# A change to a kernel

A Trainium2 kernel in raw Bass. Each change is traced through the code before it is run; then its result is given, and at the end why.

## The inputs

From the reference program:

~~~python
kernel_name = 'mk_gps_d2_gnn_r32_1f4eb2'
~~~

The reference program's inputs, by name, type and shape:

~~~text
x: float32 [3125, 256]
src: int32 [50000]
dst: int32 [50000]
edge_attr_2: float32 [50000, 2]
edge_attr_64: float32 [50000, 64]
L0_gnn_Wl1: float32 [256, 256]
L0_gnn_Wr1: float32 [256, 256]
L0_gnn_We1: float32 [2, 256]
L0_gnn_att1: float32 [256]
L0_gnn_b1: float32 [256]
L0_gnn_g1: float32 [256]
L0_gnn_beta1: float32 [256]
L0_gnn_a1: float32 []
L0_gnn_Wl2: float32 [256, 256]
L0_gnn_Wr2: float32 [256, 256]
L0_gnn_We2: float32 [2, 256]
L0_gnn_att2: float32 [256]
L0_gnn_b2: float32 [256]
L0_gnn_g2: float32 [256]
L0_gnn_beta2: float32 [256]
L0_gnn_a2: float32 []
L0_mix_Wq: float32 [4, 256, 256]
L0_mix_Wk: float32 [4, 256, 256]
L0_mix_Wv: float32 [4, 256, 256]
L0_mix_Wo: float32 [4, 256, 256]
L0_mix_bo: float32 [4, 256]
L0_mix_ln1_g: float32 [4, 256]
L0_mix_ln1_b: float32 [4, 256]
L0_mix_W1: float32 [4, 256, 1024]
L0_mix_b1: float32 [4, 1024]
L0_mix_W2: float32 [4, 1024, 256]
L0_mix_b2: float32 [4, 256]
L0_mix_ln2_g: float32 [4, 256]
L0_mix_ln2_b: float32 [4, 256]
L0_ffn_gate_w: float32 [256, 16]
L0_ffn_gate_b: float32 [16]
L0_ffn_w1: float32 [16, 256, 512]
L0_ffn_b1: float32 [16, 512]
L0_ffn_w2: float32 [16, 512, 256]
L0_ffn_b2: float32 [16, 256]
L0_ffn_gamma: float32 [256]
L0_ffn_beta: float32 [256]
L1_gnn_W_fc: float32 [256, 256]
L1_gnn_W_e: float32 [64, 256]
L1_gnn_attn_h: float32 [8, 32]
L1_gnn_attn_e: float32 [8, 32]
L1_gnn_attn_t: float32 [8, 32]
L1_gnn_bias: float32 [8, 32]
L1_mix_W_qkv: float32 [256, 768]
L1_mix_b_qkv: float32 [768]
L1_mix_W_out: float32 [256, 256]
L1_mix_b_out: float32 [256]
L1_ffn_gate_w: float32 [256, 8]
L1_ffn_gate_b: float32 [8]
L1_ffn_w1: float32 [8, 256, 1024]
L1_ffn_b1: float32 [8, 1024]
L1_ffn_w2: float32 [8, 1024, 256]
L1_ffn_b2: float32 [8, 256]
~~~

## The kernel

This version passes the check below. Parts that the changes do not touch are left out, as marked.

~~~python
from contextlib import ExitStack, contextmanager
import numpy as np
import concourse.bass as bass
from concourse import mybir
F32 = mybir.dt.float32
I32 = mybir.dt.int32
ALU = mybir.AluOpType
ACT = mybir.ActivationFunctionType
AX = mybir.AxisListType
N, D, E = 3125, 256, 50000
P = 125
NT = N // P
ET = E // P
ER = 100
EB = ET // ER
G = 16
S = 432
NG = S // G
RB = 3
# ... lines 20 to 25 left out
    def __init__(self, stage, sem, rep, total, credit=0):
        self.stage, self.sem, self.rep, self.total, self.credit = stage, sem, rep, total + credit, credit
    def begin(self, eng):
        eng.sem_inc(self.sem, self.credit)
    def at(self, value):
        value = value + self.credit
        return value if self.rep is None else self.rep * self.total + value
# ... lines 33 to 40 left out
    for sem in Stage.used:
# ... lines 42 to 59 left out
class Stage:
# ... lines 61 to 69 left out
    def ps(self, name, shape):
        n = int(np.prod(shape[1:]))
        whole = self.ctx.enter_context(self.nc.psum_tensor(f"{self.name}_{name}", [128, -(-n // 512) * 512], F32))
        flat = whole[0:shape[0], 0:n]
        return flat if len(shape) == 2 else flat.rearrange("p (a b) -> p a b", a=shape[1])
    def sem(self, name, total=0, credit=0):
        sem = self.nc.alloc_semaphore(f"{self.name}_{name}")
# ... lines 77 to 90 left out
def row_bcast(ap, parts):
# ... lines 92 to 96 left out
    return ap.broadcast_to([parts, n])
def tiles_of(ap):
    return ap.rearrange("(t p) f -> p t f", p=P)
def constants(nc, c):
    with Stage(nc, "cst") as st:
        it = st.sb("iota", [128, 512], I32)
# ... lines 103 to 106 left out
        with st.block() as block:
            @block.gpsimd
            def _(pool):
# ... lines 110 to 113 left out
                nc.gpsimd.iota(pt[:], [[0, 1]], base=0, channel_multiplier=1)
                nc.gpsimd.iota(it[:], [[1, 512]], base=0, channel_multiplier=0).then_inc(ready.sem, 1)
            @block.vector
            def _(dve):
# ... lines 118 to 125 left out
                nc.vector.tensor_copy(c.iota[:], it[:])
                nc.vector.tensor_copy(c.part[:], pt[:])
# ... lines 128 to 165 left out
def transpose_tiles(nc, name, c, src, dst_t, gcol=None, bcol=None, rep=None):
    bufs = 4
    with Stage(nc, name, rep) as st:
        pt = [[st.ps(f"pt{j}_{k}", [128, P]) for k in range(bufs)] for j in range(2)]
# ... lines 170 to 199 left out
def project(nc, name, c, h_t, w_parts, sinks, rep=None, ones=None):
    nw = len(w_parts)
    with Stage(nc, name, rep) as st:
        ps = [[st.ps(f"ps{j}_{w}", [P, w_parts[w].shape[2]]) for w in range(nw)] for j in range(2)]
        done = st.sem("done", NT)
        taken = st.sem("taken", NT)
        with st.block() as block:
            @block.tensor
            def _(pe):
                for t in range(NT):
                    if t >= 2:
                        pe.wait_ge(taken.sem, taken.at(t - 1))
                    for w in range(nw):
                        for kc in range(2):
                            last = nc.tensor.matmul(ps[t % 2][w][:], h_t[:, kc, t * P:(t + 1) * P], w_parts[w][:, kc, :], start=(kc == 0), stop=(kc == 1))
                    last.then_inc(done.sem, 1)
            @block.scalar
            def _(act):
                for t in range(NT):
                    act.wait_ge(done.sem, done.at(t + 1))
                    for w in range(nw):
                        last = nc.scalar.activation(sinks[w][:, t, 0:w_parts[w].shape[2]], ps[t % 2][w][:], ACT.Copy)
# ... lines 222 to 226 left out
def experts(nc, name, c, h_t, acc, w1, b1, w2, b2, gate, n_e, f, func, e0=None, rep=None):
    fc = f // 128
    nb = 2 if n_e > 1 else 1
    with Stage(nc, name, rep) as st:
# ... lines 231 to 236 left out
        psu = [[st.ps(f"psu{j}_{b}", [128, 4, P]) for b in range(fc // 4)] for j in range(2)]
        psy = [st.ps(f"psy{j}", [P, D]) for j in range(2)]
# ... lines 239 to 246 left out
        with st.block() as block:
            @block.sync
            def _(sp):
                for count in (act_done, down, added):
                    count.begin(sp)
                def load(e, b):
# ... lines 253 to 256 left out
                    sp.dma_start(b2s[:, b], b2[one].broadcast_to([P, D])).then_inc(loaded[b].sem, 16)
# ... lines 258 to 323 left out
def schedule(nc, c, src, dst, ea2, pick, pen):
    with Stage(nc, "sch") as st:
# ... lines 326 to 351 left out
        rowp = st.ps("rowp", [1, ET])
        colp = st.ps("colp", [ER, EB])
        sp_ = [st.ps(f"sp{j}", [P, S]) for j in range(6)]
# ... lines 355 to 362 left out
        with st.block() as block:
            @block.sync
            def _(sp):
# ... lines 366 to 375 left out
                sp.dma_start(c.xs.rearrange("(t p) f -> p t f", p=P), zeros[:].unsqueeze(1).broadcast_to([P, n, D])).then_inc(cleared.sem, 16)
# ... lines 377 to 379 left out
            def _(dve):
# ... lines 381 to 383 left out
                for b in range(EB):
                    last = nc.vector.tensor_scalar_add(tilec[:, b:b + 1], c.part[0:ER, 0:1], float(b * ER + 1))
                ch(last)
                ch(nc.vector.tensor_scalar(thr[:], c.iota[0:ER, 0:NT - 1], 1.0, float(P), ALU.add, ALU.mult))
# ... lines 388 to 394 left out
                ch(nc.vector.tensor_tensor(same[:, 0, :, 1:P], d[:, :, 1:P], d[:, :, 0:P - 1], ALU.is_equal))
# ... lines 396 to 405 left out
                ch(nc.vector.tensor_copy(cntrow[:], rowp[:]))
# ... lines 407 to 409 left out
                ch(nc.vector.tensor_copy(endc[:], colp[:]))
                ch(nc.vector.tensor_tensor(startc[:], endc[:], cnt[:], ALU.subtract))
                ch(nc.vector.tensor_tensor(goff[:], lohi[:, 0], startc[:], ALU.subtract))
                ch(nc.vector.tensor_copy(goffb[:], goff[:].unsqueeze(2).broadcast_to([ER, EB, P])))
                for b in range(EB):
                    ch(nc.vector.tensor_scalar(lt[:], c.iota[0:ER, 0:S], endc[:, b:b + 1], None, ALU.is_lt))
                    ch(nc.vector.scalar_tensor_tensor(out=pick[:, b], in0=c.iota[0:ER, 0:S], scalar=startc[:, b:b + 1], in1=lt[:],
# ... lines 417 to 419 left out
                ch(nc.vector.tensor_tensor(ntf[:], sp_[0][:], c.iota[0:P, 0:S], ALU.add))
# ... lines 421 to 439 left out
                ch(nc.vector.tensor_tensor(link[:, 1:S], first[:, 1:S], final[:, 0:S - 1], ALU.is_equal))
                ch(nc.vector.tensor_tensor(steps[:, 3, 1:S], steps[:, 1, 1:S], steps[:, 1, 0:S - 1], ALU.is_gt))
                ch(nc.vector.tensor_tensor(link[:, 1:S], link[:, 1:S], steps[:, 3, 1:S], ALU.mult))
                ch(nc.vector.tensor_tensor(single, first, final, ALU.is_equal))
# ... lines 444 to 451 left out
            def _(pe):
                pe.wait_ge(cnt_ready.sem, cnt_ready.at(1))
                for b in range(EB):
                    last = nc.tensor.matmul(rowp[0:1, b * ER:(b + 1) * ER], cnt[:, b:b + 1], c.ident[0:ER, 0:ER], start=True, stop=True)
                last.then_inc(row_ready.sem, 1)
                pe.wait_ge(end_ready.sem, end_ready.at(1))
                for b in range(EB):
                    last = nc.tensor.matmul(colp[:, b:b + 1], endrow[0:1, b * ER:(b + 1) * ER], c.ones[0:1, 0:1], start=True, stop=True)
# ... lines 460 to 473 left out
def step_rows(nc, c, pen):
    CH = 4
    SC = S // CH
    with Stage(nc, "sr") as st:
        out = st.sb("out", [SC, 7, CH, P])
        tp = [st.ps(f"tp{a}", [SC, CH, P]) for a in range(5)]
# ... lines 480 to 484 left out
        with st.block() as block:
# ... lines 486 to 497 left out
            def _(dve):
# ... lines 499 to 501 left out
                for j, edge in ((2, 0), (3, P - 1)):
                    for q in range(CH):
                        last = nc.vector.tensor_scalar(out[:, j, q, :], out[:, 4, q, :], out[:, 4, q, edge:edge + 1], None, ALU.is_equal)
# ... lines 505 to 517 left out
def edge_terms(nc, c, pick):
    GT = 8
    PT = GT // 2
    with Stage(nc, "ee") as st:
# ... lines 522 to 529 left out
        pt = [st.ps(f"pt{j}", [128, PT, P]) for j in range(2)]
        pe8 = [st.ps(f"pe{j}", [2 * HEADS, PT * P]) for j in range(2)]
        psp = [st.ps(f"psp{j}", [P, S]) for j in range(2)]
# ... lines 533 to 577 left out
                pe.wait_ge(w_ready.sem, w_ready.at(1))
                with pe.Fori(0, groups // 2) as i:
                    for j in range(2):
                        pe.wait_ge(rl[j].sem, rl[j].at(i * 16 + 16))
                        pe.wait_ge(rt_ready.sem, rt_ready.at(i * 2))
                        apart(pe, order)
                        for k in range(PT):
                            last = nc.tensor.transpose(pt[j][:, k, :], raw[:, j, 2 * k:2 * k + 2, :].rearrange("p a f -> p (a f)"), c.ident[0:P, 0:P])
                        last.then_inc(turned.sem, 1)
                    for j in range(2):
                        pe.wait_ge(rt_ready.sem, rt_ready.at(i * 2 + j + 1))
                        pe.wait_ge(ev_ready.sem, ev_ready.at(i * 2))
                        apart(pe, order)
                        nc.tensor.matmul(pe8[j][:], w16[:], rt[:, j].rearrange("p k e -> p (k e)"), start=True, stop=True).then_inc(mult.sem, 1)
            @block.scalar
            def _(act):
                ee_view = c.ee_dram.rearrange("h (g k o e) -> o h g k e", k=PT, o=2, e=P)
                with act.Fori(0, groups // 2) as i:
                    for j in range(2):
                        act.wait_ge(mult.sem, mult.at(i * 2 + j + 1))
                        act.wait_ge(stored[j].sem, stored[j].at(i * 32))
                        nc.scalar.activation(ev[:, j], pe8[j][:], ACT.Copy).then_inc(ev_ready.sem, 1)
                        act.wait_ge(ev_ready.sem, ev_ready.at(i * 2 + j + 1))
                        for o in range(2):
                            act.dma_start(ee_view[o][:, bass.ds(i * 2 + j, 1)].rearrange("h g k e -> h (g k) e"),
                                          ev[o * HEADS:(o + 1) * HEADS, j].rearrange("h (k e) -> h k e", k=PT)).then_inc(stored[j].sem, 16)
                for j in range(2):
                    act.wait_ge(stored[j].sem, stored[j].at(groups // 2 * 32))
                apart(act, order)
        with st.block() as block:
            eeh = c.ee_dram.rearrange("h (b r p) -> h r b p", b=EB, r=ER)
            @block.sync
            def _(sp):
                for h in range(HEADS):
                    sp.wait_ge(spread.sem, spread.at(h))
                    sp.dma_start(eet[:], eeh[h]).then_inc(back.sem, 16)
            @block.tensor
            def _(pe):
                for h in range(HEADS):
                    pe.wait_ge(back.sem, back.at(16 * (h + 1)))
                    if h >= 2:
                        pe.wait_ge(ev_ready.sem, ev_ready.at(groups + h - 1))
                    for b in range(EB):
                        last = nc.tensor.matmul(psp[h % 2][:], eet[:, b, :], pick[:, b, :], start=(b == 0), stop=(b == EB - 1))
                    last.then_inc(spread.sem, 1)
            @block.scalar
            def _(act):
                for h in range(HEADS):
                    act.wait_ge(spread.sem, spread.at(h + 1))
                    nc.scalar.activation(c.ee[:, :, h], psp[h % 2][:], ACT.Copy).then_inc(ev_ready.sem, 1)
def messages(nc, name, call, c, table, heads, dst_rows, edge_lin, att, acc, marks, ee):
    one = heads == 1
    dr = D // heads
    W = heads * (dr + 1)
    TW = table.shape[1]
    AW = TW if one else W
    K1 = P + 2 if one else P
    R = G * heads
    PAIRS = G // 2
    QS = G // 4
    with Stage(nc, name) as st:
        rows = st.sb("rows", [P, RB, G, TW])
        cur = st.sb("cur", [P, RB, G], I32)
        oh = st.sb("oh", [P, RB, G, P])
        oht = st.sb("oht", [K1, RB, G * P])
        pens = st.sb("pens", [R, RB, 4, P])
        hid = st.sb("hid", [P, G, D]) if one else None
        lgr = st.sb("lgr", [P, RB, G]) if one else None
        lin_e = st.sb("lin_e", [P, S]) if one else None
        lg = st.sb("lg", [P, R])
        run = st.sb("run", [R, 3, P])
        ends = st.sb("ends", [R, 2])
        cin = st.sb("cin", [R, 2])
        ends_row = st.sb("ends_row", [1, 2, heads, G + 1])
        carry = st.sb("carry", [1, 2, heads, G + 1])
        gates = None if one else st.sb("gates", [1, 2, heads, G + 1])
        cin_row = st.sb("cin_row", [1, 2, heads, G])
        arg = st.sb("arg", [P, R])
        ex = st.sb("ex", [P, RB, R])
        delta = st.sb("delta", [1, heads])
# ... lines 658 to 667 stand in the diff
        landed = [[Count(st, c.landed[q][k], call, 64 * (NG // RB)) for k in range(4)] for q in range(RB)]
        hots_landed = [st.sem(f"hots_landed{q}") for q in range(RB)]
        pens_landed = [st.sem(f"pens_landed{q}") for q in range(RB)]
        oh_ready = st.sem("oh_ready")
        oht_ready = st.sem("oht_ready")
        z_ready = st.sem("z_ready")
        z_used = st.sem("z_used", credit=3)
        lg_ready = st.sem("lg_ready")
        lg_turned = st.sem("lg_turned")
        ends_ready = st.sem("ends_ready")
        ends_turned = st.sem("ends_turned")
        cin_ready = st.sem("cin_ready")
        cin_turned = st.sem("cin_turned")
        run_ready = st.sem("run_ready")
        run_turned = st.sem("run_turned")
        arg_ready = st.sem("arg_ready")
        ex_ready = st.sem("ex_ready")
        facp_ready = st.sem("facp_ready")
        fac_ready = st.sem("fac_ready", credit=1)
        scaled = st.sem("scaled")
        summed = st.sem("summed")
        combined = st.sem("combined", credit=3)
        hots_in = 32 if one else 16
        loops = (NG - 3) // RB
        def at_steps(g, n=G):
            return bass.ds(g * G, n)
        def pair_bank(u, p):
            return (u * PAIRS + p) % 3
        def sum_bank(u, k):
            return (u * G + k) % 3
        assert (NG - 3) % RB == 0 and (RB * PAIRS) % 3 == 0 and (RB * G) % 3 == 0
        with st.block() as block:
            @block.gpsimd
            def _(pool):
                def gather(g, u, i, first):
                    q = u % RB
                    pool.wait_ge(slot_ready.sem, slot_ready.at(g + 1))
                    pool.sem_inc(issued.sem, 1)
                    for b in range(4):
                        if not first:
                            pool.wait_ge(summed.sem, summed.at((g - RB) * G + (b + 1) * QS))
                            pool.sem_inc(issued.sem, 1)
                        for k in range(b * QS, (b + 1) * QS):
                            nc.gpsimd.indirect_dma_start(out=rows[:, q, k, :], out_offset=None, in_=table,
                                                         in_offset=bass.IndirectOffsetOnAxis(ap=cur[:, q, k:k + 1], axis=0)).then_inc(landed[q][b].sem, 16)
                for g in range(RB):
                    gather(g, g, 0, True)
                with pool.Fori(0, NG // RB - 1) as i:
                    for u in range(RB, 2 * RB):
                        gather(i * RB + u, u, i, False)
            @block.sync
            def _(sp):
                def load(g, u, first):
                    q = u % RB
                    if not first:
                        sp.wait_ge(z_ready.sem, z_ready.at((g - RB + 1) * (PAIRS if one else 1)))
                        sp.wait_ge(run_ready.sem, run_ready.at(g - RB + 1))
                    sp.dma_start(oht[0:P, q], c.rel_d[bass.ds(g, 1)].broadcast_to([P, G * P])).then_inc(hots_landed[q].sem, 16)
                    if one:
                        sp.dma_start(oht[P:P + 2, q], c.ea_d[:, bass.ds(g, 1)].rearrange("j a n -> j (a n)")).then_inc(hots_landed[q].sem, 16)
                    for h in range(heads):
                        sp.dma_start(pens[h * G:(h + 1) * G, q].rearrange("r a p -> r (a p)"), c.pen_d[at_steps(g)]).then_inc(pens_landed[q].sem, 16)
                for count in (z_used, combined, fac_ready):
                    count.begin(sp)
                for g in range(RB):
                    load(g, g, True)
                with sp.Fori(0, NG // RB - 1) as i:
                    for u in range(RB, 2 * RB):
                        load(i * RB + u, u, False)
            @block.vector
            def _(dve):
                ch = Chain(dve, order)
                def take_sources(g, u):
# ... lines 741 to 749 stand in the diff
                        dve.wait_ge(z_ready.sem, z_ready.at(g * PAIRS + k // 2 + 1))
                    last = nc.vector.scalar_tensor_tensor(out=hid[:, k, :], in0=zp[:, pair_bank(u, k // 2), (k % 2) * D:(k % 2 + 1) * D], scalar=0.0, in1=att[:],
                                                          op0=ALU.max, op1=ALU.mult, accum_out=lgr[:, u % RB, k:k + 1])
                    if k % 2 == 1:
                        last.then_inc(z_used.sem, 1)
                def logits(g, u, lap):
                    if one:
                        dve.wait_ge(z_used.sem, z_used.at((g + 1) * PAIRS))
                        ch(nc.vector.tensor_tensor(lgr[:, u % RB], lgr[:, u % RB], rows[:, u % RB, :, W], ALU.add))
                        nc.vector.tensor_tensor(lg[:], lgr[:, u % RB], lin_e[:, at_steps(g)], ALU.add).then_inc(lg_ready.sem, 1)
                    else:
                        l3 = lg[:].rearrange("p (h k) -> p k h", h=heads)
                        z3 = zp[:, u % 3, 0:R].rearrange("p (k h) -> p k h", h=heads)
                        for b in range(4):
                            dve.wait_ge(landed[u % RB][b].sem, landed[u % RB][b].at(lap * 64 + 64))
                        apart(dve, order)
                        dve.wait_ge(z_ready.sem, z_ready.at(g + 1))
                        ch(nc.vector.tensor_tensor(l3, z3, rows[:, u % RB, :, W:], ALU.add))
                        dve.sem_inc(z_used.sem, 1)
                        ch(nc.vector.tensor_tensor(l3, l3, ee[:, at_steps(g), :], ALU.add))
                        nc.vector.scalar_tensor_tensor(out=lg[:], in0=lg[:], scalar=SLOPE, in1=lg[:], op0=ALU.mult, op1=ALU.max).then_inc(lg_ready.sem, 1)
                def own_maxima(g, u, lap):
                    dve.wait_ge(pens_landed[u % RB].sem, pens_landed[u % RB].at(lap * 16 * heads + 16 * heads))
                    dve.wait_ge(lg_turned.sem, lg_turned.at(g + 1))
                    nc.vector.tensor_tensor_scan(run[:, 0, :], pens[:, u % RB, 0, :], lgp, -BIG, ALU.add, ALU.max)
                    ch(nc.vector.tensor_tensor_scan(run[:, 1, ::-1], pens[:, u % RB, 1, ::-1], lgp[:, ::-1], -BIG, ALU.add, ALU.max))
                    nc.vector.tensor_copy(ends[:, 0:1], run[:, 0, P - 1:P])
                    nc.vector.tensor_copy(ends[:, 1:2], run[:, 1, 0:1]).then_inc(ends_ready.sem, 1)
                    ch(nc.vector.tensor_tensor(run[:, 2, :], run[:, 0, :], run[:, 1, :], ALU.max))
                def carries(g):
                    flat = lambda a: a.rearrange("p h k -> p (h k)")
                    if not one:
                        nc.vector.tensor_copy(gates[:, 0], c.gf[:, bass.ds(g, 1), :].broadcast_to([1, heads, G + 1]))
                        nc.vector.tensor_copy(gates[:, 1], c.gb[:, bass.ds(g, 1), :].broadcast_to([1, heads, G + 1]))
                    nc.vector.tensor_copy(ends_row[:, 0, :, 0], carry[:, 0, :, G])
                    dve.wait_ge(ends_turned.sem, ends_turned.at(g + 1))
                    nc.vector.tensor_copy(ends_row[:, 0, :, 1:G + 1], rowp[:, 0:R].rearrange("p (h k) -> p h k", h=heads))
                    ch(nc.vector.tensor_copy(ends_row[:, 1, :, 0:G], rowp[:, R:2 * R].rearrange("p (h k) -> p h k", h=heads)))
                    gf = c.gf[:, bass.ds(g, 1), :].rearrange("p a k -> p (a k)") if one else flat(gates[:, 0])
                    gb = c.gb[:, bass.ds(g, 1), :].rearrange("p a k -> p (a k)") if one else flat(gates[:, 1])
                    nc.vector.tensor_tensor_scan(flat(carry[:, 0]), gf, flat(ends_row[:, 0]), -BIG, ALU.add, ALU.max)
                    ch(nc.vector.tensor_tensor_scan(flat(carry[:, 1])[:, ::-1], gb, flat(ends_row[:, 1])[:, ::-1], -BIG, ALU.add, ALU.max))
                    nc.vector.tensor_tensor(cin_row[:, 0], carry[:, 0, :, 0:G], c.gl[:, at_steps(g)].unsqueeze(1).broadcast_to([1, heads, G]), ALU.add)
                    nc.vector.tensor_tensor(cin_row[:, 1], carry[:, 1, :, 1:G + 1], c.gl[:, bass.ds(g * G + 1, G)].unsqueeze(1).broadcast_to([1, heads, G]), ALU.add).then_inc(cin_ready.sem, 1)
                def maxima(g, u):
                    dve.wait_ge(cin_turned.sem, cin_turned.at(g + 1))
                    ch(nc.vector.tensor_copy(cin[:], colp))
                    for j in range(2):
                        last = nc.vector.scalar_tensor_tensor(out=run[:, 2, :], in0=pens[:, u % RB, 2 + j, :], scalar=cin[:, j:j + 1], in1=run[:, 2, :], op0=ALU.add, op1=ALU.max)
                        if j == 0:
                            ch(last)
                    last.then_inc(run_ready.sem, 1)
                def arguments(g, u):
                    dve.wait_ge(run_turned.sem, run_turned.at(g + 1))
                    nc.vector.tensor_tensor(arg[:], lg[:], runt, ALU.subtract)
                    if one:
                        nc.vector.tensor_tensor(rows[:, u % RB, :, W], runt, c.last[:, at_steps(g)], ALU.mult)
                        if marks:
                            nc.vector.tensor_copy(rows[:, u % RB, :, W + 2:W + 4], c.eas[:, at_steps(g), :])
                    ch(nc.vector.tensor_tensor(delta[:], carry[:, 0, :, 0], runt[0:1, :].rearrange("p (h k) -> p h k", h=heads)[:, :, 0], ALU.subtract))
                    nc.vector.tensor_scalar(delta[:], delta[:], c.link[:, bass.ds(g * G, 1)], None, ALU.mult).then_inc(arg_ready.sem, 1)
                def scale(g, u, b):
                    if b == 0:
                        dve.wait_ge(ex_ready.sem, ex_ready.at(g + 1))
                    r4 = rows[:, u % RB, b * QS:(b + 1) * QS, 0:W].rearrange("p k (h f) -> p k h f", h=heads)
                    e3 = ex[:, u % RB].rearrange("p (h k) -> p k h", h=heads)[:, b * QS:(b + 1) * QS, :]
                    nc.vector.tensor_tensor(r4, r4, e3.unsqueeze(3).broadcast_to([P, QS, heads, dr + 1]), ALU.mult).then_inc(scaled.sem, QS)
                def node_tiles(g, half):
                    return load_row(nc, mybir.EngineType.DVE, c.nt_row[0:1, bass.ds(g * G + half * (G // 2), G // 2)], NT)
                def rescale(g, u, nt):
                    dve.wait_ge(fac_ready.sem, fac_ready.at(g + 1))
                    dve.wait_ge(combined.sem, combined.at(g * G))
                    if one:
                        a_t = acc[:, bass.ds(nt, 1), 0:W].rearrange("p a f -> p (a f)")
                        ch(nc.vector.tensor_scalar(a_t, a_t, fac[:, u % RB, 0:1], None, ALU.mult))
                    else:
                        a_t = acc[:, bass.ds(nt, 1), :].rearrange("p a (h f) -> p (a h) f", h=heads)
                        ch(nc.vector.tensor_tensor(a_t, a_t, fac[:, u % RB].unsqueeze(2).broadcast_to([P, heads, dr + 1]), ALU.mult))
                def combine(g, u, k, nt):
                    a_t = acc[:, bass.ds(nt, 1), :].rearrange("p a f -> p (a f)")
                    dve.wait_ge(combined.sem, combined.at(g * G + k))
                    dve.wait_ge(summed.sem, summed.at(g * G + k + 1))
                    nc.vector.tensor_tensor(a_t, a_t, agp[:, sum_bank(u, k), 0:AW], ALU.add).then_inc(combined.sem, 1)
                def body(j, u, i, first=False, final=False, spare=True):
                    nts = None
                    for k in range(G):
                        if not first and k % (G // 2) == 0:
                            nts = node_tiles(j - 1, k // (G // 2))
                        if not first and k == 0:
                            rescale(j - 1, u - 1, nts[0])
                        if one and not final:
                            relu(j + 1, u + 1, k)
                        if not first:
                            combine(j - 1, u - 1, k, nts[k % (G // 2)])
                        if k == 1:
                            own_maxima(j, u, i + u // RB)
                        if k == 3:
                            carries(j)
                        if k == 5:
                            maxima(j, u)
                        if k == 8:
                            arguments(j, u)
                        if k == 9 and not final and spare:
                            node_hots(j + 2, u + 2, i + (u + 2) // RB)
                            take_sources(j + RB, u)
                        if k == 11 and not final:
                            edge_hots(j + 1, u + 1)
                        if not one and k in (12, 13, 14, 15):
# ... lines 858 to 863 stand in the diff
                node_hots(1, 1, 0)
                edge_hots(0, 0)
                ch(nc.vector.memset(acc[:], 0.0))
                nc.vector.memset(carry[:], -BIG)
                ch(nc.vector.memset(ends_row[:], -BIG))
                if one:
                    ch(nc.vector.tensor_scalar(lin_e[:], c.eas[:, 0:S, 0], edge_lin[:, 0:1], None, ALU.mult))
                    ch(nc.vector.scalar_tensor_tensor(out=lin_e[:], in0=c.eas[:, 0:S, 1], scalar=edge_lin[:, 1:2], in1=lin_e[:], op0=ALU.mult, op1=ALU.add))
                    for k in range(G):
                        relu(0, 0, k)
                logits(0, 0, 0)
                per = (1 + 2 + 1 + 2 + 2 + 1) if one else (2 + 2 + 1 + 2 + 2 + 1)
                body(0, 0, 0, first=True)
                per = 1 + (1 if one else 2) + 2 + 2 + 2 + 1
                with ch.loop(loops, RB * per) as i:
                    for u in range(1, RB + 1):
                        body(i * RB + u, u, i)
                body(NG - 2, NG - 2, 0, spare=False)
                body(NG - 1, NG - 1, 0, final=True)
                nts = None
                for k in range(G):
                    if k % (G // 2) == 0:
                        nts = node_tiles(NG - 1, k // (G // 2))
                    if k == 0:
                        rescale(NG - 1, NG - 1, nts[0])
                    combine(NG - 1, NG - 1, k, nts[k % (G // 2)])
            @block.tensor
            def _(pe):
                def node_tiles(g, half):
                    return load_row(nc, mybir.EngineType.PE, c.nt_row[0:1, bass.ds(g * G + half * (G // 2), G // 2)], NT)
                def score(g, u, k, nt, lap):
                    d_t = dst_rows[0:K1, bass.ds(nt, 1), :].rearrange("p a f -> p (a f)")
                    hots = oht[:, u % RB, k * P:(k + 1) * P]
                    if k == 0:
                        pe.wait_ge(oht_ready.sem, oht_ready.at(g + 1))
                    if one:
                        z = zp[:, pair_bank(u, k // 2), (k % 2) * D:(k % 2 + 1) * D]
                        if k % 2 == 0:
                            pe.wait_ge(z_used.sem, z_used.at(g * PAIRS + k // 2 - 2))
                        nc.tensor.matmul(z, hots, d_t, start=True, stop=False)
                        if k % QS == 0:
                            b = k // QS
                            pe.wait_ge(landed[u % RB][b].sem, landed[u % RB][b].at(lap * 64 + 64))
                        last = nc.tensor.matmul(z, c.ident[0:P, 0:P], rows[:, u % RB, k, 0:D], start=False, stop=True)
                        if k % 2 == 1:
                            last.then_inc(z_ready.sem, 1)
                    else:
                        if k == 0:
                            pe.wait_ge(z_used.sem, z_used.at(g - 2))
                        last = nc.tensor.matmul(zp[:, u % 3, k * heads:(k + 1) * heads], hots, d_t, start=True, stop=True)
# ... lines 914 to 919 stand in the diff
                def turn_ends(g):
                    pe.wait_ge(ends_ready.sem, ends_ready.at(g + 1))
                    apart(pe, order)
                    nc.tensor.matmul(rowp[:, 0:R], ends[:, 0:1], c.ident[0:R, 0:R], start=True, stop=True)
                    nc.tensor.matmul(rowp[:, R:2 * R], ends[:, 1:2], c.ident[0:R, 0:R], start=True, stop=True).then_inc(ends_turned.sem, 1)
                def turn_carries(g):
                    pe.wait_ge(cin_ready.sem, cin_ready.at(g + 1))
                    apart(pe, order)
                    for j in range(2):
# ... lines 929 to 935 stand in the diff
                    pe.wait_ge(oh_ready.sem, oh_ready.at(g + 1))
                    pe.wait_ge(arg_ready.sem, arg_ready.at(g + 1))
                    nc.tensor.matmul(facp, oh[0:1, u % RB, 0, :], delta[:], start=True, stop=True).then_inc(facp_ready.sem, 1)
                def aggregate(g, u, k):
                    if one or k % QS == 0:
                        pe.wait_ge(scaled.sem, scaled.at(g * G + k + (1 if one else QS)))
                    pe.wait_ge(combined.sem, combined.at(g * G + k - 2))
                    nc.tensor.matmul(agp[:, sum_bank(u, k), 0:AW], oh[:, u % RB, k, :], rows[:, u % RB, k, 0:AW], start=True, stop=True).then_inc(summed.sem, 1)
                def body(j, u, i, first=False, final=False):
                    nts = None
                    for p in range(PAIRS):
                        if not final and p % (PAIRS // 2) == 0:
                            nts = node_tiles(j + 1, p // (PAIRS // 2))
                        if not final:
                            for k in (2 * p, 2 * p + 1):
                                score(j + 1, u + 1, k, nts[k % (G // 2)], i + (u + 1) // RB)
                        if not first:
                            aggregate(j - 1, u - 1, 2 * p)
                            aggregate(j - 1, u - 1, 2 * p + 1)
                        if p == 0:
                            turn_logits(j)
                        if p == 1:
                            turn_ends(j)
                        if p == 2:
                            turn_carries(j)
                        if p == 3:
                            turn_run(j)
                        if p == 4:
                            spread_factor(j, u)
                nts = None
                for k in range(G):
                    if k % (G // 2) == 0:
                        nts = node_tiles(0, k // (G // 2))
                    score(0, 0, k, nts[k % (G // 2)], 0)
                body(0, 0, 0, first=True)
                with pe.Fori(0, loops) as i:
                    for u in range(1, RB + 1):
                        body(i * RB + u, u, i)
                body(NG - 2, NG - 2, 0)
                body(NG - 1, NG - 1, 0, final=True)
                for k in range(G):
                    aggregate(NG - 1, NG - 1, k)
            @block.scalar
            def _(act):
                def weights(g, u):
                    act.wait_ge(arg_ready.sem, arg_ready.at(g + 1))
                    nc.scalar.activation(ex[:, u % RB], arg[:], ACT.Exp).then_inc(ex_ready.sem, 1)
                def factors(g, u):
                    act.wait_ge(facp_ready.sem, facp_ready.at(g + 1))
                    nc.scalar.activation(fac[:, u % RB], facp, ACT.Exp).then_inc(fac_ready.sem, 1)
                def scale(g, u, k):
                    if k == 0:
                        act.wait_ge(ex_ready.sem, ex_ready.at(g + 1))
                    r = rows[:, u % RB, k, 0:W]
                    nc.scalar.activation(r, r, ACT.Copy, scale=ex[:, u % RB, k:k + 1]).then_inc(scaled.sem, 1)
                def body(j, u):
                    weights(j, u)
                    if one:
                        for k in range(4):
                            scale(j, u, k)
                    factors(j, u)
                    if one:
                        for k in range(4, G):
                            scale(j, u, k)
                body(0, 0)
                with act.Fori(0, loops) as i:
                    for u in range(1, RB + 1):
                        body(i * RB + u, u)
                body(NG - 2, NG - 2)
                body(NG - 1, NG - 1)
def load_all(nc, name, pairs, rep=None):
    with Stage(nc, name, rep) as st:
        landed = st.sem("landed", 16 * len(pairs))
        with st.block() as block:
            @block.sync
            def _(sp):
                for dst, src in pairs:
                    sp.dma_start(dst, src, allow_slow_non_contiguous=True).then_inc(landed.sem, 16)
                sp.wait_ge(landed.sem, landed.at(16 * len(pairs)))
                apart(sp, landed)
# ... lines 1016 to 1019 left out
def over_tiles(ap):
    return ap.unsqueeze(1).broadcast_to([P, NT, ap.shape[1]])
def over_features(ap, n=D):
    return ap.unsqueeze(2).broadcast_to([P, NT, n])
def softmax_attention(nc, name, c, q, k, v, wo, bo, m, tmp, rep=None):
# ... lines 1025 to 1027 left out
    with Stage(nc, name, rep) as st:
# ... lines 1029 to 1039 left out
        ctx = [st.ps(f"ctx{j}", [128, D + 1]) for j in range(2)]
        tp = st.ps("tp", [128, 2, 128])
        mp = st.ps("mp", [128, 2, D])
        pq = [st.ps(f"pq{j}", [128, 2, P]) for j in range(2)]
        py = [st.ps(f"py{j}", [P, D]) for j in range(2)]
# ... lines 1045 to 1067 left out
        with st.block() as block:
            @block.vector
            def _(dve):
# ... lines 1071 to 1074 left out
                ch(nc.vector.tensor_tensor(th, qh, qmax[:].unsqueeze(2).broadcast_to([P, TH, DH]), ALU.subtract))
# ... lines 1076 to 1088 left out
                nc.vector.tensor_tensor(qh[:, 0:TV], th[:, 0:TV], qsum[:, 0:TV].unsqueeze(2).broadcast_to([P, TV, DH]), ALU.mult).then_inc(q_ready.sem, 1)
# ... lines 1090 to 1100 left out
            def _(pool):
                pool.wait_ge(order.sem, order.at(10))
                nc.gpsimd.tensor_tensor(qh[:, TV:], th[:, TV:], qsum[:, TV:].unsqueeze(2).broadcast_to([P, TH - TV, DH]), ALU.mult).then_inc(q_ready.sem, 1)
# ... lines 1104 to 1156 left out
def square_attention(nc, name, c, q, k, v, tmp):
    with Stage(nc, name) as st:
# ... lines 1159 to 1162 left out
        kvp = [st.ps(f"kvp{j}", [128, D]) for j in range(2)]
        knp = st.ps("knp", [128, 2])
        pq = [st.ps(f"pq{j}", [128, 2, P]) for j in range(2)]
        py = [st.ps(f"py{j}", [P, D]) for j in range(2)]
# ... lines 1167 to 1253 left out
def first_of(nc, ch, c, val, top, hot, low, n_e):
    ch(nc.vector.tensor_tensor(hot[:], val, top.unsqueeze(2).broadcast_to([P, NT, n_e]), ALU.is_equal))
    ib = c.iota_low[:, 0:n_e].unsqueeze(1).broadcast_to([P, NT, n_e])
    ch(nc.vector.tensor_tensor(hot[:], hot[:], ib, ALU.mult))
    ch(nc.vector.tensor_reduce(low[:], hot[:], AX.X, ALU.min))
    ch(nc.vector.tensor_tensor(hot[:], low[:].unsqueeze(2).broadcast_to([P, NT, n_e]), ib, ALU.is_equal))
# ... lines 1260 to 1316 left out
def place(nc, name, c, hots, gate, n_e, cap, tiles, slot, back, expert_row):
    k_n = len(hots)
    with Stage(nc, name) as st:
        both = st.sb("both", [P, NT, n_e])
# ... lines 1321 to 1329 left out
        pos = st.ps("pos", [P, NT * n_e])
        totp = st.ps("totp", [P, NT * n_e])
# ... lines 1332 to 1335 left out
        with st.block() as block:
            @block.vector
            def _(dve):
                ch = Chain(dve, order)
                ch(nc.vector.tensor_scalar(upper[:], c.iota[0:P, 0:P], c.part[0:P, 0:1], None, ALU.is_ge))
# ... lines 1341 to 1357 left out
                ch(nc.vector.tensor_scalar_mul(kept[:, 1], c.iota[0:P, 0:NT], float(P)))
                ch(nc.vector.tensor_tensor(cmp[:], kept[:, 1].unsqueeze(1).broadcast_to([P, n_e, NT]), total.unsqueeze(2).broadcast_to([P, n_e, NT]), ALU.is_lt))
# ... lines 1360 to 1367 left out
                if cap is not None:
                    ch(nc.vector.tensor_scalar(kept[:, 1], kept[:, 1], c.part[0:P, 0:1], float(tiles * P), ALU.add, ALU.add))
# ... lines 1370 to 1375 left out
                ch(nc.vector.tensor_tensor(of_tile[:], bounds[0:1, 1].unsqueeze(1).broadcast_to([1, tiles, n_e]),
                                           c.iota[0:1, 0:tiles].unsqueeze(2).broadcast_to([1, tiles, n_e]), ALU.is_le))
# ... lines 1378 to 1396 left out
def dispatched_experts(nc, name, c, x, k_n, slot, expert_row, wr, b2r, loaded, w2, n_e, f, tiles, xs, ys, base):
# ... lines 1398 to 1403 left out
    with Stage(nc, name) as st:
# ... lines 1405 to 1426 left out
        with Stage(nc, name + "t") as s2:
# ... lines 1428 to 1432 left out
            pt = [s2.ps(f"pt{j}", [128, 2, P]) for j in range(2)]
            psu = [[s2.ps(f"psu{j}_{b}", [128, 4, P]) for b in range(fc // 4)] for j in range(2)]
            psy = [s2.ps(f"psy{j}", [P, D]) for j in range(2)]
# ... lines 1436 to 1602 left out
def batch_norm_prelu(nc, name, c, h, g, b, a1, tmp, add):
    with Stage(nc, name) as st:
        mean = st.sb("mean", [P, D])
        rstd = st.sb("rstd", [P, D])
        s1 = st.ps("s1", [P, D])
        s2 = st.ps("s2", [P, D])
# ... lines 1609 to 1657 left out
def head_weights(nc, name, w, att, out):
    with Stage(nc, name) as st:
        prod = st.sb("prod", [128, 2, D])
        steps = [lambda: nc.vector.tensor_tensor(prod[:], w, att[:].unsqueeze(1).broadcast_to([128, 2, D]), ALU.mult),
                 lambda: nc.vector.tensor_reduce(out, prod[:].rearrange("p c (h d) -> p c h d", h=HEADS), AX.X, ALU.add)]
        elementwise(nc, name + "e", steps)
def program(nc, I, out):
# ... lines 1665 to 1675 left out
    with Stage(nc, "c") as st:
        c.ident, c.ones, c.iota = st.sb("ident", [128, 128]), st.sb("ones", [128, 128]), st.sb("iota", [128, 512])
        c.ones_row, c.blocks, c.part = st.sb("ones_row", [1, 512]), st.sb("blocks", [128, 128]), st.sb("part", [128, 1])
# ... lines 1679 to 1697 left out
        with Stage(nc, "mx") as s1:
# ... lines 1699 to 1704 left out
            with nc.Fori(0, 4) as l:
# ... lines 1706 to 1708 left out
                with Stage(nc, "wa") as s2:
# ... lines 1710 to 1714 left out
                    load_all(nc, "lwa", [(w[i][:], wsrc(n)) for i, n in enumerate(("Wq", "Wk", "Wv", "Wo"))]
                             + [(gb[:, 0], csrc("ln1_g")), (gb[:, 1], csrc("ln1_b")), (bo[:], row("bo").broadcast_to([P, D]))], rep=l)
# ... lines 1717 to 1727 left out
        with Stage(nc, "g0") as s1:
            mean = s1.sb("mean", [P, 2, NT])
            for n in "12":
# ... lines 1731 to 1733 left out
                with Stage(nc, "gv" + n) as s2:
# ... lines 1735 to 1738 left out
                    with Stage(nc, "gw" + n) as s3:
# ... lines 1740 to 1745 left out
                        load_all(nc, "lwg" + n, [(wl[:], halves(par("Wl"))), (wr[:], halves(par("Wr"))),
                                                 (xr[P:P + 2], par("We").unsqueeze(1).broadcast_to([2, NT + 1, D]))]
# ... lines 1748 to 1751 left out
                        elementwise(nc, "lin" + n, [
# ... lines 1753 to 1756 left out
                            lambda: TT(prod[0:P, 0:2, :], rows[0:P, 2:4], att2[0:P].unsqueeze(1).broadcast_to([P, 2, D]), ALU.mult),
# ... lines 1758 to 1819 left out
        with Stage(nc, "g1") as s1:
# ... lines 1821 to 1825 left out
            with Stage(nc, "ga") as s2:
# ... lines 1827 to 1860 left out
                elementwise(nc, "cl3", [lambda: nc.vector.tensor_scalar(zero[:], d, 0.0, None, ALU.is_equal),
                                        lambda: TT(d, d, zero[:], ALU.add),
                                        lambda: nc.vector.reciprocal(d, d),
                                        lambda: TT(r4, acc4[:, :, :, 0:DH], d.unsqueeze(3).broadcast_to([P, NT, HEADS, DH]), ALU.mult),
# ... lines 1865 to 1868 left out
            with Stage(nc, "ma") as s2:
# ... lines 1870 to 1873 left out
                with Stage(nc, "mw") as s3:
                    w = [s3.sb(f"w{j}", [128, 2, D]) for j in range(3)]
                    wsrc = halves(I["L1_mix_W_qkv"])
                    load_all(nc, "lw3", [(w[j][:], wsrc[:, :, j * D:(j + 1) * D]) for j in range(3)]
                             + [(bq[:, j], bsrc[j:j + 1].broadcast_to([P, D])) for j in range(3)] + [(bq[:, 3], row_bcast(I["L1_mix_b_out"], P))])
# ... lines 1879 to 1890 left out
        with Stage(nc, "m1") as s1:
# ... lines 1892 to 1948 left out
~~~

## The check

Each version is built for the chip and then run in the instruction-level simulator with its race detector on. The run must end, and the outputs must be finite and agree with the reference within bounds. A version can fail by a data race, a semaphore race, a deadlock, NaN or inf, wrong values, a read of memory that it has not written, or a refusal by the build. The simulator fills memory that was never written with NaN and refuses most reads of bytes that still belong to an earlier tile.

## Change 1, to the kernel above

~~~diff
--- before.py
+++ after.py
@@ -658,10 +658,11 @@
         fac = st.sb("fac", [P, RB, heads])
         zp = st.ps("zp", [P, 3, 512])
         agp = st.ps("agp", [P, 3, 512])
-        m1 = st.ps("m1", [128, 512])
-        m2 = st.ps("m2", [128, 512])
-        lgp, rowp, colp = m1[0:R, 0:P], m1[0:1, 128:128 + 2 * R], m1[0:R, 384:386]
-        runt, facp = m2[0:P, 0:R], m2[0:P, 128:128 + heads]
+        turns = st.ps("turns", [128, 512])
+        lgp, rowp, colp = turns[0:R, 0:P], turns[0:1, 0:2 * R], turns[0:R, 256:258]
+        runt, facp = turns[0:P, 264:264 + R], turns[0:P, 400:400 + heads]
+        fixed = st.ps("fixed", [P, 512])
+        iota_ps, part_ps = fixed[:, 0:P], fixed[:, P:P + 1]
         order = st.sem("order")
         slot_ready = st.sem("slot_ready")
         issued = st.sem("issued")
@@ -741,9 +742,9 @@
                     copy_ts(nc, cur[:, u % RB, :], c.src_s[:, at_steps(g)]).then_inc(slot_ready.sem, 1)
                 def node_hots(g, u, lap):
                     dve.wait_ge(hots_landed[u % RB].sem, hots_landed[u % RB].at(lap * hots_in + hots_in))
-                    nc.vector.tensor_scalar(oht[0:P, u % RB], oht[0:P, u % RB], c.part[0:P, 0:1], None, ALU.is_equal).then_inc(oht_ready.sem, 1)
+                    nc.vector.tensor_tensor(oht[0:P, u % RB], oht[0:P, u % RB], part_ps.broadcast_to([P, G * P]), ALU.is_equal).then_inc(oht_ready.sem, 1)
                 def edge_hots(g, u):
-                    nc.vector.tensor_tensor(oh[:, u % RB], c.iota[0:P, 0:P].unsqueeze(1).broadcast_to([P, G, P]),
+                    nc.vector.tensor_tensor(oh[:, u % RB], iota_ps.unsqueeze(1).broadcast_to([P, G, P]),
                                             c.rel[:, at_steps(g)].unsqueeze(2).broadcast_to([P, G, P]), ALU.is_equal).then_inc(oh_ready.sem, 1)
                 def relu(g, u, k):
                     if k % 2 == 0:
@@ -858,6 +859,8 @@
                             scale(j, u, k - 12)
                     if not final:
                         logits(j + 1, u + 1, i + (u + 1) // RB)
+                nc.vector.tensor_copy(iota_ps, c.iota[0:P, 0:P])
+                ch(nc.vector.tensor_copy(part_ps, c.part[0:P, 0:1]))
                 for q in range(RB):
                     take_sources(q, q)
                 node_hots(0, 0, 0)
@@ -914,6 +917,7 @@
                         if k == G - 1:
                             last.then_inc(z_ready.sem, 1)
                 def turn_logits(g):
+                    pe.wait_ge(fac_ready.sem, fac_ready.at(g))
                     pe.wait_ge(lg_ready.sem, lg_ready.at(g + 1))
                     apart(pe, order)
                     nc.tensor.transpose(lgp, lg[:], c.ident[0:P, 0:P]).then_inc(lg_turned.sem, 1)
@@ -929,7 +933,6 @@
                         last = nc.tensor.matmul(colp[:, j:j + 1], cin_row[:, j].rearrange("p h k -> p (h k)"), c.ones[0:1, 0:1], start=True, stop=True)
                     last.then_inc(cin_turned.sem, 1)
                 def turn_run(g):
-                    pe.wait_ge(fac_ready.sem, fac_ready.at(g))
                     pe.wait_ge(run_ready.sem, run_ready.at(g + 1))
                     nc.tensor.matmul(runt, run[:, 2, :], c.ident[0:R, 0:R], start=True, stop=True).then_inc(run_turned.sem, 1)
                 def spread_factor(g, u):
~~~

### Trace

1. Hunks in order.
 - PSUM: `m1` and `m2` (one bank each) become `turns` (one bank), holding `lgp`, `rowp`, `colp`, `runt` and `facp`. A new bank `fixed` holds `iota_ps` (columns 0..124) and `part_ps` (column 125).
 - `node_hots`: `tensor_scalar` with `c.part` becomes `tensor_tensor` with `part_ps` broadcast over G*P = 2000 elements.
 - `edge_hots`: `c.iota` becomes `iota_ps`.
 - DVE prologue: two copies fill the `fixed` bank, the second under `ch`.
 - `turn_logits` gains a `fac_ready` wait, and `turn_run` loses the same wait.

2. Space and layout. `zp` takes 3 banks, `agp` 3, `turns` 1 and `fixed` 1: 8 of 8, as before. R is 16 for one head, and at most 128 because `lgp` has R partitions. At R = 128, `rowp` is 0..255, `colp` 256..257, `runt` 264..391 and `facp` starts at 400. The only overlap is `lgp` (0..124) with `rowp` (0..2R-1). At R = 16, `rowp` is 0..31, still inside `lgp`. This overlap is new, and the five views share a bank in which no two engines may meet.

3. Does `rowp` overwrite logits still needed? `lgp` is read only by the two scans of `own_maxima`. The second is under `ch`; then come the copies to `ends`, the last with `.then_inc(ends_ready.sem, 1)`. `turn_ends(g)` starts with `pe.wait_ge(ends_ready.sem, ends_ready.at(g + 1))`. The scans are therefore finished when PE writes `rowp`. Later consumers, such as `arguments`, read `lg` in SBUF, so `lgp` is dead by then.

4. Does `lgp` of lap g+1 overwrite a live `rowp`? `carries(g)` copies `rowp` into `ends_row`, its second copy under `ch`, before it raises `cin_ready`. On the DVE queue, `logits(g+1)`, which raises `lg_ready`, comes after `carries(g)`. PE writes `lgp` only after `lg_ready.at(g + 2)`, so the old contents are spent.

5. Bank meetings between PE and DVE in `turns`, lap g. The hand-offs run: `lg_ready`, transpose, `lg_turned`, scans, `ends_ready`, two matmuls, `ends_turned`, copies, `cin_ready`, two matmuls, `cin_turned`, the `cin` copy under `ch`, `run_ready`, matmul to `runt`, `run_turned`, `arguments`. In `arguments` the reads of `runt` are the `arg` subtract, for one head the `rows` multiply, and the first `delta` op under `ch`. Only the following `delta` op raises `arg_ready`. `spread_factor` waits for that before writing `facp`. PE's other instructions in between, `score` and `aggregate`, write `zp` and `agp`. Each side leaves the bank before the other enters.

6. Where does ACT stand? `factors(g)` reads `facp` after `facp_ready.at(g + 1)`. The next PE write in the bank is now `turn_logits(g+1)`, formerly in a different bank. Without a wait that transpose would meet the ACT read. The added `pe.wait_ge(fac_ready.sem, fac_ready.at(g))` has credit 1:
 - g = 0 asks for 1, which SP's `begin` supplies.
 - g = 1 asks for 2, so `factors(0)` has finished.
 - g = 13 asks for 14, thirteen factors done.
 - g = 26 asks for 27, so `factors(25)` has finished.
 DVE's first read of lap g+1 follows `lg_turned`, which follows this wait, so ACT and DVE do not read the bank together either. Within a lap, ACT's read comes after `arg_ready`, past all of DVE's reads.

7. What did the wait in `turn_run` guard? It guarded `facp` and `runt` in `m2`, and, through `run_turned`, the rewriting of `arg` and `delta`. `arguments(g)` writes `arg` while `weights(g-1)` may read it. ACT runs `weights(g-1)` before `factors(g-1)`, and `turn_logits(g)` now waits for the latter. DVE reaches `arguments(g)` through `lg_turned`, so the order still holds and is established earlier.

8. Can the earlier wait close a cycle? `turn_logits(g)` stands at p = 0 of `body(g)`. It needs `factors(g-1)`, which needs `spread_factor(g-1)` at p = 4 of the previous PE body and `arguments(g-1)` at k = 8 of DVE's previous body. ACT places at most `weights` and four `scale` calls before it, and those need only `ex_ready` from the same lap. For g = 1, DVE's `body(0)` arguments need `turn_run(0)`, with nothing from lap 1. In the middle, DVE in `body(g-1)` before k = 8 needs `summed` and `combined` for g-2. PE provides these aggregates in `body(g-1)`, interleaved up to p = 3 before `turn_run`; DVE's combines up to k = 8 need aggregate 8, at p = 4, which precedes `spread_factor` and needs `combined` only up to k - 2. None of them waits on lap g's transpose. The last lap has the same shape, and no cycle appears.

9. Accumulation bits. Every matmul into `turns` has `start=True, stop=True`, and none adds to an earlier result. The Trainium skill (PSUM) says `first_mm` clears bits over the bank, not data. So `rowp`'s second matmul, and `colp` or `runt` beside older columns, lose nothing.

10. Operand legality. `node_hots` has one SBUF input and one PSUM input; `edge_hots` has `iota_ps` in PSUM and `c.rel` in SBUF. The skill's PSUM page allows VectorE one tensor input from PSUM, and both keep to one. The copies write F32, a 4-byte dtype. `part_ps` [P,1] broadcast to [P,2000] matches `oht[0:P, q]`, which has G * P = 2000 columns. No GpSimd instruction or DMA names `fixed`.

11. Who writes `fixed` before its first read? Both copies are the first DVE instructions shown after the helper definitions, ahead of `node_hots(0, 0)`. The first copy has no `ch` of its own, but the second, issued behind it on the strict FIFO DVE, carries `ch`. That call has to wait at once, since `own_maxima` reads `run` directly after one. Widths 0..124 and column 125 are exactly what is read. No other engine touches this bank.

12. Values and counts. `iota_ps` and `part_ps` are F32 copies of small integers, so `is_equal` gives the same hots. The extra `ch` lies before `ch.loop(loops, RB * per)`, and neither `node_hots` nor `edge_hots` uses `ch`, so `per` stays right. The body of `Chain` is left out; no printed line in `messages` waits for a literal value of `order`.

13. Weighing. The riskiest new access is the transpose into `turns` against ACT's read of `facp`. It is closed by `pe.wait_ge(fac_ready.sem, fac_ready.at(g))` at the head of `turn_logits`. Next comes `rowp` over `lgp`, closed by `ends_ready`. No fault remains on the printed lines, so the forecast is a pass.

Verdict before the run: it passes the check (chance of passing: 90 in 100).

### Result

The version passed the check. It also gave the right result on a Trainium2 chip.

## Why change 1 passed

A near version failed with a data race:

~~~text
PsumBankConflict: PSUM bank conflict (core 0): PE WRITE(msg1_turns) and the earlier Activation READ(msg1_turns) both use PSUM bank 6, partitions 0-31, and nothing orders them: the earlier instruction is Activation instruction #1758 and engine PE is only synchronized with Activation instructions through #1755.
Prior Instruction I-8373 : ACT Activation wait:S[msg1_facp_ready]>=1 out=[dt.float32@msg1_fac_set:[[3, 125], [1, 1]]] in=[dt.float32@msg1_turns_set+400:[[512, 125], [1, 1]], 0, 1, 0] func=ActivationFunctionType.Exp  update:S[msg1_fac_ready]++1
[cut]
~~~

From that version to this one:

~~~diff
--- before.py
+++ after.py
@@ -918,4 +918,5 @@
                             last.then_inc(z_ready.sem, 1)
                 def turn_logits(g):
+                    pe.wait_ge(fac_ready.sem, fac_ready.at(g))
                     pe.wait_ge(lg_ready.sem, lg_ready.at(g + 1))
                     apart(pe, order)
@@ -933,5 +934,4 @@
                     last.then_inc(cin_turned.sem, 1)
                 def turn_run(g):
-                    pe.wait_ge(fac_ready.sem, fac_ready.at(g))
                     pe.wait_ge(run_ready.sem, run_ready.at(g + 1))
                     nc.tensor.matmul(runt, run[:, 2, :], c.ident[0:R, 0:R], start=True, stop=True).then_inc(run_turned.sem, 1)
~~~

The easiest place to break is ACT's read of `facp` in `factors(g-1)` against PE's next write in the bank. In the kernel before the change, `lgp` lay in `m1` and `facp` in `m2`, so the transpose of `turn_logits(g)` could run beside that read; the wait in `turn_run` came before the first PE write in `m2`. With everything in `turns`, the first PE write of a lap is the transpose. `pe.wait_ge(fac_ready.sem, fac_ready.at(g))` now precedes it. With credit 1 it asks for 2 at g = 1, hence `factors(0)` finished.

The near version left that line in `turn_run`. Its message shows a PE write of `msg1_turns` against the Activation read at `msg1_turns_set+400`, which is `facp`, with `facp_ready`>=1: `factors(0)`. The PE instruction is not printed; likely it is the transpose of `turn_logits(1)`.

The columns differ, yet the rule, in both the message and the PSUM skill page, is that two engines may not use one bank in the same partitions unordered. The other hand-offs close by `ends_ready`, `cin_ready`, `run_ready` and `arg_ready`. `fixed` is used by DVE alone.

The trace in hindsight. The forecast was right, and step 6 decided it: it names the same pair as the near version's message and the added wait. Its counts hold: 1, 2, 14 and 27 for g = 0, 1, 13 and 26.

Step 8 has a false clause: for g = 1, `body(0)` arguments need `turn_run(0)`, "with nothing from lap 1". With one head, `relu(1, 1, k)` for k = 0 to 8 stands ahead on DVE, so `z_ready` for pairs 0 to 4 of lap 1 is needed, up to `z_ready.at(13)`. PE scores those pairs by p = 4, before `spread_factor(0)`, so no cycle follows. The middle laps, where the step names only `summed` and `combined`, have the same `z_ready` wait through `relu(g, ...)`, met in the same way. The step also says that `weights` and the four `scale` calls need only `ex_ready`; `weights` waits for `arg_ready`, which `arguments` of the same lap raises, so the conclusion stands.

Steps 11 and 12 rest partly on `Chain`, which is left out; the pass settles that doubt for the checker, and the right chip result agrees.

To carry over. When PSUM views from separate banks are merged into one, find the first write of each lap in the merged bank and check that it waits for the last read by every other engine, disjoint columns included. A wait that guarded one old bank may stand too late.
